# A change to a kernel

A Trainium2 kernel in raw Bass. Each change is traced through the code before it is run; then its result is given, and at the end why.

## The inputs

From the reference program:

~~~python
kernel_name = 'mk_seq_preln_d1_jaxref_r8_e99c20'
~~~

The reference program's inputs, by name, type and shape:

~~~text
L0_attn_hidden_size: float32 [2, 1024, 512]
L0_attn_Wq_c: float32 [192, 512]
L0_attn_bq_c: float32 [192]
L0_attn_Wq_up: float32 [6144, 192]
L0_attn_bq_up: float32 [6144]
L0_attn_Wkv_c: float32 [128, 512]
L0_attn_bkv_c: float32 [128]
L0_attn_Wkv_up: float32 [8192, 64]
L0_attn_bkv_up: float32 [8192]
L0_attn_Wo: float32 [512, 128]
L0_attn_bo: float32 [512]
L0_ffn_k0: bool [512, 512]
L0_ffn_s0: float32 []
L0_ffn_k1: bool [512, 512]
L0_ffn_s1: float32 []
L0_ffn_k2: bool [512, 512]
L0_ffn_s2: float32 []
~~~

## The kernel

This version passes the check below. Parts that the changes do not touch are left out, as marked.

~~~python
from contextlib import ExitStack
import numpy as np
import concourse.bass as bass
from concourse import mybir
F32 = mybir.dt.float32
F32R = mybir.dt.float32r
U8 = mybir.dt.uint8
ACT = mybir.ActivationFunctionType
ALU = mybir.AluOpType
AX = mybir.AxisListType
ds = bass.ds
P = 128
NH = 32
NOPE, ROPE, VH = 128, 64, 128
QHEAD = NOPE + ROPE
QL, KVL = 192, 64
QB = QL - P
HID = 512
KT = HID // P
BATCH, SEQ = 2, 1024
TOK = BATCH * SEQ
TT = TOK // P
BLK = 512
NB = TOK // BLK
UN = BLK // P
KEYT = SEQ // P
NG = NB * NH
EPS = 1e-5
SCALE = float(1.0 / np.sqrt(QHEAD))
EXC = round(HID * 0.8)
INH = float(np.float32(-0.8 / (1.0 - 0.8)))
R_WK, R_BK, R_BQ, R_QR, R_N = 256, 320, 321, 322, 450
HG = 4
def f32(ap):
    return ap.bitcast(F32)
def prepare(nc, dram, keep):
    with ExitStack() as ctx:
        sb = lambda n, s, d=F32: ctx.enter_context(nc.sbuf_tensor(n, s, d))
        ps = lambda n: ctx.enter_context(nc.psum_tensor(n, [P, 512], F32))
        sem = lambda n: ctx.enter_context(nc.semaphore(n))
        raw = [sb(f"raw{i}", [P, HG, R_N]) for i in range(2)]
        full = sb("w_full", [P, HG, 2, P])
        high = sb("w_high", [P, HG, 2, P], F32R)
# ... lines 44 to 53 left out
        eps, ones = sb("eps", [P, 1]), sb("ones", [P, P])
# ... lines 55 to 61 left out
        bias_in, w_in, absorbed, emptied, split_done, const = (
            sem(n) for n in ("bias_in", "w_in", "absorbed", "emptied", "split_done", "const"))
# ... lines 64 to 68 left out
        W = 66
# ... lines 70 to 72 left out
        ident = keep["ident"]
        block = ctx.enter_context(nc.Block())
        @block.gpsimd
        def _(pool):
            for free in (emptied, xnT_ready, proj_out, c_out, split_done, xn_used, *split_out):
                pool.sem_inc(free, 1)
            nc.gpsimd.memset(ident[:], 0.0).then_inc(const, 1)
            nc.gpsimd.memset(ones[:], 1.0).then_inc(const, 1)
            nc.gpsimd.memset(eps[:], EPS).then_inc(const, 1)
            pool.wait_ge(const, 3)
            nc.gpsimd.affine_select(out=ident[:], in_=ident[:], compare_op=ALU.not_equal, fill=1.0, base=0,
                                    pattern=[[-1, P]], channel_multiplier=1).then_inc(const, 1)
        @block.sync
        def _(sp):
            def load(g, i):
                sp.dma_start(raw[i][:], dram["raw"][g].rearrange("p (h c) -> p h c", h=HG)).then_inc(raw_in[i], 16)
            def store(g, i):
                sp.dma_start(dram["weff"][g].rearrange("h p c -> p h c"),
                             f32(split[i][:].rearrange("p h t c -> p h (t c)"))).then_inc(split_out[i], 16)
# ... lines 92 to 182 left out
        def _(dve):
# ... lines 184 to 186 left out
            def link(ins):
                count[0] += 1
                ins.then_inc(done, 1)
                dve.wait_ge(done, count[0])
            dve.wait_ge(bias_in, 16)
            link(v.tensor_scalar(keep["beff"][KVL:P, :], bqr[KVL:P, :], SCALE, None, ALU.mult))
            per = 4
            with dve.Fori(0, groups // 2) as g2:
                for i in range(2):
# ... lines 196 to 212 left out
                    v.tensor_tensor(split[i][QB:P, :, 2, :], full[QB:P, :, 1, :], f32(high[QB:P, :, 1, :]),
                                    ALU.subtract).then_inc(split_done, 1)
            for t in range(TT):
                if t % UN == 0:
# ... lines 217 to 221 left out
            dve.wait_ge(std_done, 1)
            v.reciprocal(rstd[:], std[:]).then_inc(step, 1)
            dve.wait_ge(step, 2 * TT + 1)
            with dve.Fori(0, TT // 2) as t2:
                for i in range(2):
# ... lines 227 to 229 left out
                    v.tensor_scalar(xn[i][:], x_all[:, ds(t, 1), :].rearrange("p o d -> p (o d)"),
                                    mv[:, ds(t, 1), 0], rstd[:, ds(t, 1)], ALU.subtract, ALU.mult).then_inc(xn_ready, 1)
            with dve.Fori(0, NB) as n:
                tok = ds(n * BLK, BLK)
                for j, (src, rows, hi, lo) in enumerate(((kvf, P, "kvTH", "kvTL"), (qaf, P, "qaH", "qaL"), (qbf, QB, "qbH", "qbL"))):
                    dve.wait_ge(proj_out, 3 * n + j + 2)
                    v.tensor_copy(keep[hi][:, tok], src[:]).then_inc(step, 1)
                    dve.wait_ge(step, 2 * TT + 1 + 4 * n + j + 1)
                    v.tensor_tensor(keep[lo][0:rows, tok], src[0:rows, :], f32(keep[hi][0:rows, tok]), ALU.subtract)
                dve.wait_ge(c_done, n + 1)
                v.tensor_copy(keep["c_all"][:, ds(n * NH * UN, NH * UN)].rearrange("p (h u) -> p u h", h=NH),
                              psD[:, 0:UN * NH].rearrange("p (u h) -> p u h", u=UN)).then_inc(c_out, 1)
                dve.wait_ge(n_done, n + 1)
                four = psN[:, 0:UN * KVL].rearrange("p (u c) -> p u c", u=UN)
                v.tensor_copy(keep["kvn"][:, ds(UN * n, UN), 0:KVL], four).then_inc(step, 1)
                dve.wait_ge(step, 2 * TT + 1 + 4 * n + 4)
                v.tensor_tensor(keep["kvn"][:, ds(UN * n, UN), KVL:P], four, f32(keep["kvn"][:, ds(UN * n, UN), 0:KVL]),
                                ALU.subtract).then_inc(c_out, 1)
class Counts:
    @staticmethod
    def filled(g, k):
        if isinstance(g, int):
            if g == -1:
                return 1
            if g == 0:
                return k
            if g == NG - 1 and k > 6:
                return 10 * g + k - 2
            if g == NG:
                return 10 * g + (k - 2 if k < 2 else 0)
        return 10 * g + k - 1
    @staticmethod
    def emptied(g, k):
        if isinstance(g, int):
            if g == -1:
                return 1
            if g == NG or (g == NG - 1 and k > 6):
                return 9 * g + k - 1
        return 9 * g + k
def attention(nc, dram, keep):
    with ExitStack() as ctx:
        sb = lambda n, s, d=F32: ctx.enter_context(nc.sbuf_tensor(n, s, d))
        sem = lambda n: ctx.enter_context(nc.semaphore(n))
        weff = [sb(f"weff{i}", [P, 3, P], F32R) for i in range(2)]
        wv = [sb(f"wv{i}", [P, VH]) for i in range(2)]
        qeH = [sb(f"qeH{i}", [P, BLK], F32R) for i in range(2)]
        qeL = [sb(f"qeL{i}", [P, BLK], F32R) for i in range(2)]
        prob = [sb(f"prob{i}", [P, SEQ]) for i in range(2)]
        PTH = [sb(f"PTH{i}", [P, KEYT, BLK], F32R) for i in range(2)]
        PTL = [sb(f"PTL{i}", [P, KEYT, BLK], F32R) for i in range(2)]
        onorm, rsum_b = sb("onorm", [P, BLK]), sb("rsum_b", [P, BLK])
        mx, shift = sb("mx", [P, 2 * UN]), sb("shift", [P, 2 * UN])
        rs, rinv = sb("rs", [P, 2 * UN]), sb("rinv", [P, UN])
        bv, ones = sb("bv", [NH, VH]), sb("ones_row", [NH, BLK])
        S = ctx.enter_context(nc.psum_tensor("S", [P, 2, SEQ], F32))
        X = ctx.enter_context(nc.psum_tensor("X", [P, 2, BLK], F32))
        O = ctx.enter_context(nc.psum_tensor("O", [P, BLK], F32))
        V = ctx.enter_context(nc.psum_tensor("V", [P, BLK], F32))
        weff_in = [sem(f"weff_in{i}") for i in range(2)]
        wv_in = [sem(f"wv_in{i}") for i in range(2)]
        names = ("bv_in", "ones_set", "scores_ready", "max_ready", "shift_ready", "probs_ready", "x_filled",
                 "high_out", "low_out", "recip_ready", "recip_out", "pv_done", "onorm_ready", "wv_done",
                 "vsum_ready", "vsum_out")
        (bv_in, ones_set, scores_ready, max_ready, shift_ready, probs_ready, x_filled, high_out, low_out,
         recip_ready, recip_out, pv_done, onorm_ready, wv_done, vsum_ready, vsum_out) = (sem(n) for n in names)
        ident = keep["ident"]
        filled, emptied = Counts.filled, Counts.emptied
        block = ctx.enter_context(nc.Block())
        def steps(eng, body, after=0):
            for b in range(NB):
                for h in (0, 1):
                    body(b * NH + h, b, h, h)
                with eng.Fori(1, NH // 2 - 1) as pair:
                    for par in range(2):
                        body(b * NH + 2 * pair + par, b, 2 * pair + par, par)
                for h in (NH - 2, NH - 1):
                    body(b * NH + h, b, h, h % 2)
            for g in range(NG, NG + after):
                body(g, NB, g - NG, g % 2)
        def exists(g):
            return not isinstance(g, int) or 0 <= g < NG
        def half(g, par):
            return g // 2 if isinstance(g, int) else (g - par) // 2
        def last_unit_events(g):
            return [(g, k, UN - 1, k) for k in (0, 1)]
        @block.sync
        def _(sp):
            sp.dma_start(bv[:], dram["bv"]).then_inc(bv_in, 16)
            def load(g, h, par):
                if not isinstance(g, int) or g >= 2:
                    sp.wait_ge(x_filled, filled(g - 3, 6))
                sp.dma_start(f32(weff[par][:].rearrange("p t c -> p (t c)")), dram["weff_h"][h]).then_inc(weff_in[par], 16)
            for b in range(NB):
                for h in range(4):
                    load(b * NH + h, h, h % 2)
                with sp.Fori(2, NH // 2) as pair:
                    for par in range(2):
                        load(b * NH + 2 * pair + par, 2 * pair + par, par)
        @block.gpsimd
        def _(pool):
            nc.gpsimd.memset(ones[:], 1.0).then_inc(ones_set, 1)
            def load(g, h, par):
                if not isinstance(g, int) or g >= 2:
                    pool.wait_ge(wv_done, g - 1)
                pool.dma_start(wv[par][:], dram["wv"][h]).then_inc(wv_in[par], 16)
            for b in range(NB):
                for h in range(2):
                    load(b * NH + h, h, h)
                with pool.Fori(1, NH // 2) as pair:
                    for par in range(2):
                        load(b * NH + 2 * pair + par, 2 * pair + par, par)
        @block.tensor
        def _(pe):
            mm = nc.tensor.matmul
            def project_queries(g, b, par, turn, k):
                pe.wait_ge(weff_in[par], 16 * turn)
                tok = slice(b * BLK, (b + 1) * BLK)
                out = X[:, 0, :]
                w = weff[par]
                mm(out, w[:, 0, :], keep["qaH"][:, tok], start=True, stop=False)
                mm(out, w[:, 0, :], keep["qaL"][:, tok], start=False, stop=False)
                mm(out, w[:, 1, :], keep["qaH"][:, tok], start=False, stop=False)
                mm(out, w[:, 2, :], keep["qbH"][:, tok], start=False, stop=False)
                mm(out, w[0:QB, 2, :], keep["qbL"][0:QB, tok], start=False, stop=True).then_inc(x_filled, 1)
            def transposes(g, unit, k, part):
                for j in range(4):
                    last = nc.tensor.transpose(X[:, k % 2, j * P:(j + 1) * P],
                                               prob[unit % 2][:, (4 * part + j) * P:(4 * part + j + 1) * P], ident[:])
                last.then_inc(x_filled, 1)
            project_queries(0, 0, 0, 1, 6)
            def body(g, b, h, par):
                on = exists(g)
                batch = b // 2
                def scores(u):
                    if u == 0:
                        pe.wait_ge(low_out, emptied(g - 1, 6))
                    if not isinstance(g, int) or 4 * g + u >= 2:
                        pe.wait_ge(probs_ready, 4 * g + u - 1)
                    q = slice(u * P, (u + 1) * P)
                    for c in range(2):
                        keys = slice(batch * SEQ + c * BLK, batch * SEQ + (c + 1) * BLK)
                        out = S[:, u % 2, c * BLK:(c + 1) * BLK]
                        mm(out, qeH[par][:, q], keep["kvTH"][:, keys], start=True, stop=False)
                        mm(out, qeH[par][:, q], keep["kvTL"][:, keys], start=False, stop=False)
                        last = mm(out, qeL[par][:, q], keep["kvTH"][:, keys], start=False, stop=True)
                    last.then_inc(scores_ready, 1)
                def pv(first, last_):
                    kb = ((b * NH + h - 1) // NH if isinstance(h, int) else b) // 2
                    for n in range(first, last_):
                        kt, src = n // 2, (PTH, PTL)[n % 2]
                        ins = mm(O[:], keep["kvn"][:, kb * KEYT + kt, :], src[1 - par][:, kt, :],
                                 start=(n == 0), stop=(n == 2 * KEYT - 1))
                    if last_ == 2 * KEYT:
                        ins.then_inc(pv_done, 1)
                before = exists(g - 1) and not (isinstance(g, int) and g == 0)
                if on:
                    scores(0)
                if before:
                    pe.wait_ge(probs_ready, 4 * g)
                    pe.wait_ge(low_out, emptied(g - 1, 8))
                    transposes(g, UN - 1, 0, 0)
                    if isinstance(g, int) and g == 1:
                        pe.wait_ge(low_out, emptied(0, 7))
                    else:
                        pe.wait_ge(recip_out, g - 1)
                    transposes(g, UN - 1, 1, 1)
                if on:
                    scores(1)
                    pe.wait_ge(probs_ready, 4 * g + 1)
                    pe.wait_ge(low_out, emptied(g - 1, 6) if isinstance(g, int) and g == 0 else emptied(g, 0))
                    transposes(g, 0, 2, 0)
                    if before:
                        pe.wait_ge(low_out, emptied(g, 1))
                    transposes(g, 0, 3, 1)
                if isinstance(h, int) and h == 1 and on:
                    pe.wait_ge(bv_in, 16)
                    pe.wait_ge(ones_set, 1)
                    if b:
                        product(g, b, h, par)
                        pe.wait_ge(vsum_out, b)
                    mm(V[:], bv[:], ones[:], start=True, stop=False)
                elif not isinstance(g, int) or g >= 2:
                    product(g, b, h, par)
                if before:
                    if not isinstance(g, int) or g >= 2:
                        pe.wait_ge(onorm_ready, g - 1)
                    pe.wait_ge(low_out, emptied(g, 1))
                    pv(0, 5)
                if on:
                    scores(2)
                    pe.wait_ge(probs_ready, 4 * g + 2)
                    pe.wait_ge(low_out, emptied(g, 2))
                    transposes(g, 1, 4, 0)
                    pe.wait_ge(low_out, emptied(g, 3))
                    transposes(g, 1, 5, 1)
                    if exists(g + 1):
                        nb, turn = (b, half(g, par) + 1 + par) if not isinstance(g, int) else ((g + 1) // NH, (g + 1) // 2 + 1)
                        pe.wait_ge(low_out, emptied(g, 4))
                        project_queries(g + 1, nb, 1 - par, turn, 6)
                if before:
                    pv(5, 10)
                if on:
                    scores(3)
                    pe.wait_ge(probs_ready, 4 * g + 3)
                    pe.wait_ge(low_out, emptied(g, 5))
                    if exists(g + 1):
                        transposes(g, 2, 7, 0)
                        pe.wait_ge(low_out, emptied(g, 6))
                        transposes(g, 2, 8, 1)
                    else:
                        transposes(g, 2, 7, 0)
                        transposes(g, 2, 8, 1)
                if before:
                    pv(10, 16)
                    pe.wait_ge(recip_ready, g)
                    pe.wait_ge(low_out, emptied(g, 7 if on else 1))
                    for u in range(UN):
                        last = nc.tensor.transpose(X[:, 1, u * P:(u + 1) * P], rinv[:, u:u + 1].to_broadcast([P, P]), ident[:])
                    last.then_inc(x_filled, 1)
            def product(g, b, h, par):
                pe.wait_ge(wv_in[par], 16 * half(g, par))
                pe.wait_ge(onorm_ready, g - 1)
                end = isinstance(h, int) and h == 1
                ins = mm(V[:], wv[par][:], onorm[:], start=False, stop=end)
                ins.then_inc(wv_done, 1)
            steps(pe, body, after=2)
        @block.scalar
        def _(act):
            def high(g, k, out):
                act.wait_ge(x_filled, filled(g, k))
                nc.scalar.activation(out, X[:, k % 2, :].rearrange("p (k c) -> p k c", k=4), ACT.Copy).then_inc(high_out, 1)
            def high_q(g, h, par, k=6):
                act.wait_ge(x_filled, filled(g, k))
                nc.scalar.activation(qeH[par][:], X[:, 0, :], ACT.Identity, bias=keep["beff"][:, ds(h, 1)]).then_inc(high_out, 1)
            high_q(-1, 0, 0)
            def body(g, b, h, par):
                on, before = exists(g), exists(g - 1) and not (isinstance(g, int) and g == 0)
                def exp(u):
                    col = par * UN + u
                    act.wait_ge(shift_ready, 4 * g + u + 1)
                    nc.scalar.activation(prob[u % 2][:], S[:, u % 2, :], ACT.Exp, bias=shift[:, col:col + 1],
                                         accum_out=rs[:, col:col + 1]).then_inc(probs_ready, 1)
                def pt(u, part, p):
                    return PTH[p][:, 4 * part:4 * part + 4, u * P:(u + 1) * P]
                if not isinstance(g, int) or g >= 2:
                    act.wait_ge(x_filled, filled(g - 1, 9))
                    if not isinstance(g, int) or g >= 3:
                        act.wait_ge(onorm_ready, g - 2)
                    nc.scalar.activation(rsum_b[:], X[:, 1, :], ACT.Copy).then_inc(recip_out, 1)
                if before:
                    for part in range(2):
                        high(g, part, pt(UN - 1, part, 1 - par))
                if on:
                    exp(0)
                    if not isinstance(g, int) or g >= 2:
                        act.wait_ge(pv_done, g - 1)
                    for part in range(2):
                        high(g, 2 + part, pt(0, part, par))
                    exp(1)
                    for part in range(2):
                        high(g, 4 + part, pt(1, part, par))
                    if exists(g + 1):
                        nh = h + 1 if not isinstance(g, int) else (h + 1) % NH
                        high_q(g, nh, 1 - par)
                    exp(2)
                    for part in range(2):
                        high(g, 7 + part, pt(2, part, par))
                    exp(3)
            steps(act, body, after=2)
        @block.vector
        def _(dve):
            v = nc.vector
            def low(g, k, u, part, p):
                dve.wait_ge(high_out, emptied(g, k))
                at = (slice(None), slice(4 * part, 4 * part + 4), slice(u * P, (u + 1) * P))
                v.tensor_tensor(PTL[p][at], X[:, k % 2, :].rearrange("p (k c) -> p k c", k=4), f32(PTH[p][at]),
                                ALU.subtract).then_inc(low_out, 1)
            def low_q(g, h, par):
                dve.wait_ge(high_out, emptied(g, 6))
                v.scalar_tensor_tensor(out=qeL[par][:], in0=X[:, 0, :], scalar=keep["beff"][:, ds(h, 1)],
                                       in1=f32(qeH[par][:]), op0=ALU.add, op1=ALU.subtract).then_inc(low_out, 1)
            low_q(-1, 0, 0)
            def body(g, b, h, par):
                on, before = exists(g), exists(g - 1) and not (isinstance(g, int) and g == 0)
                def maximum(u):
                    col = par * UN + u
                    bias = keep["c_all"][:, ds((b * NH + h) * UN + u, 1)]
                    dve.wait_ge(scores_ready, 4 * g + u + 1)
                    v.reduce_max(mx[:, col:col + 1], S[:, u % 2, :], AX.X).then_inc(max_ready, 1)
                    dve.wait_ge(max_ready, 4 * g + u + 1)
                    v.scalar_tensor_tensor(out=shift[:, col:col + 1], in0=mx[:, col:col + 1], scalar=bias, in1=bias,
                                           op0=ALU.add, op1=ALU.subtract, reverse1=True).then_inc(shift_ready, 1)
                if not isinstance(g, int) or g >= 2:
                    dve.wait_ge(pv_done, g - 1)
                    dve.wait_ge(recip_out, g - 1)
                    if not isinstance(g, int) or g >= 3:
                        dve.wait_ge(wv_done, g - 2)
                    v.tensor_tensor(onorm[:], O[:], rsum_b[:], ALU.mult).then_inc(onorm_ready, 1)
                if on:
                    maximum(0)
                if before:
                    for part in range(2):
                        low(g, part, UN - 1, part, 1 - par)
                    dve.wait_ge(probs_ready, 4 * g)
                    v.reciprocal(rinv[:], rs[:, (1 - par) * UN:(2 - par) * UN]).then_inc(recip_ready, 1)
                if on:
                    maximum(1)
                    for part in range(2):
                        low(g, 2 + part, 0, part, par)
                if isinstance(h, int) and h == 1 and b:
                    dve.wait_ge(wv_done, b * NH)
                    v.tensor_copy(keep["vsum"][:, (b - 1) * BLK:b * BLK], V[:]).then_inc(vsum_out, 1)
                if on:
                    maximum(2)
                    for part in range(2):
                        low(g, 4 + part, 1, part, par)
                    if exists(g + 1):
                        nh = h + 1 if not isinstance(g, int) else (h + 1) % NH
                        low_q(g, nh, 1 - par)
                    maximum(3)
                    for part in range(2):
                        low(g, 7 + part, 2, part, par)
            steps(dve, body, after=2)
def feed_forward(nc, dram, keep):
    with ExitStack() as ctx:
        sb = lambda n, s, d=F32: ctx.enter_context(nc.sbuf_tensor(n, s, d))
        sem = lambda n: ctx.enter_context(nc.semaphore(n))
# ... lines 557 to 560 left out
        row, row2 = sb("row", [P, KT]), sb("row2", [P, KT, 2])
# ... lines 562 to 569 left out
        B = [ctx.enter_context(nc.psum_tensor(f"B{i}", [P, 512], F32)) for i in range(4)]
# ... lines 571 to 574 left out
        ident = keep["ident"]
        MM = 20
        block = ctx.enter_context(nc.Block())
        @block.sync
        def _(sp):
            sp.dma_start(wo[:], dram["woT"]).then_inc(c_in, 16)
            sp.dma_start(bo[:], dram["bo"].partition_broadcast(P)).then_inc(c_in, 16)
            for j in range(3):
                sp.dma_start(kraw[:, j], dram[f"k{j}"].rearrange("(k p) n -> p k n", p=P)).then_inc(c_in, 16)
                sp.dma_start(sc[:, j:j + 1], dram[f"s{j}"].partition_broadcast(P)).then_inc(c_in, 16)
            with sp.Fori(0, NB) as n:
                sp.wait_ge(stored, 16 * n + 1)
                sp.dma_start(x1[:], dram["x"][ds(n * BLK, BLK), :].rearrange("(t p) d -> p t d", p=P)).then_inc(x_in, 16)
                sp.wait_ge(y_done, UN * n + UN + 1)
                sp.dma_start(dram["out"][ds(n * BLK, BLK), :].rearrange("(t p) d -> p t d", p=P), y[:]).then_inc(stored, 16)
            sp.wait_ge(stored, 16 * NB + 1)
        @block.gpsimd
        def _(pool):
            for free in (stored, y_done, mm_done):
                pool.sem_inc(free, 1)
            nc.gpsimd.memset(row[:], 1.0).then_inc(const, 1)
            nc.gpsimd.memset(eps[:], EPS).then_inc(const, 1)
            pool.wait_ge(const, 2)
            nc.gpsimd.affine_select(out=row[:], in_=row[:], compare_op=ALU.is_ge, fill=INH, base=EXC - 1,
                                    pattern=[[-P, KT]], channel_multiplier=-1).then_inc(const, 1)
# ... lines 600 to 632 left out
        def _(act):
            act.wait_ge(const, 4)
            with act.Fori(0, NB) as n:
                act.wait_ge(mm_done, 1 + MM * n)
                nc.scalar.activation(vs[:], keep["vsum"][:, ds(n * BLK, BLK)], ACT.Copy).then_inc(vs_ready, 1)
                act.wait_ge(stats, 2 * UN * n + 2 * UN)
                nc.scalar.activation(std[:], mv[:, :, 1], ACT.Sqrt, bias=eps[:]).then_inc(std_done, 1)
                for k in range(KT):
                    act.wait_ge(mm_done, 1 + MM * n + UN + k + 1)
                    nc.scalar.activation(aH[0][:, k, :], B[k][:], ACT.Copy).then_inc(high_in, 1)
                for i in range(2 * KT):
                    layer, m = divmod(i, KT)
                    act.wait_ge(mm_done, 1 + MM * n + 8 + i + 1)
                    if i >= 2:
                        act.wait_ge(split_h, 2 * KT * n + i - 1)
                    nc.scalar.activation(hf[m % 2][:], B[m][:], ACT.Relu, scale=sc2[:, layer:layer + 1]).then_inc(relu_done, 1)
# ... lines 649 to 696 left out
def layer(nc, dram):
    with ExitStack() as ctx:
        sb = lambda n, s, d=F32: ctx.enter_context(nc.sbuf_tensor(n, s, d))
        keep = {
            "ident": sb("ident", [P, P]), "beff": sb("beff", [P, NH]), "c_all": sb("c_all", [P, NG * UN]),
            "kvTH": sb("kvTH", [P, TOK], F32R), "kvTL": sb("kvTL", [P, TOK], F32R),
            "kvn": sb("kvn", [P, TT, P], F32R),
            "qaH": sb("qaH", [P, TOK], F32R), "qaL": sb("qaL", [P, TOK], F32R),
            "qbH": sb("qbH", [P, TOK], F32R), "qbL": sb("qbL", [P, TOK], F32R),
            "vsum": sb("vsum", [P, TOK]),
        }
        prepare(nc, dram, keep)
        attention(nc, dram, keep)
        feed_forward(nc, dram, keep)
# ... lines 711 to 735 left out
def kernel(**inputs):
# ... lines 737 to 740 left out
    dram = {n: nc.dram_tensor("in_" + n, v.shape, mybir.dt.from_np(v.dtype), kind="ExternalInput").ap()
            for n, v in arrays.items()}
    dram["out"] = nc.dram_tensor("out", (TOK, HID), F32, kind="ExternalOutput").ap()
    dram["weff"] = nc.dram_tensor("weff_scratch", (NH // HG, HG, P, 3 * P), F32, kind="Internal").ap()
    dram["weff_h"] = dram["weff"].rearrange("g h p c -> (g h) p c")
    layer(nc, dram)
# ... lines 747 to 749 left out
~~~

## The check

Each version is built for the chip and then run in the instruction-level simulator with its race detector on. The run must end, and the outputs must be finite and agree with the reference within bounds. A version can fail by a data race, a semaphore race, a deadlock, NaN or inf, wrong values, a read of memory that it has not written, or a refusal by the build. The simulator fills memory that was never written with NaN and refuses most reads of bytes that still belong to an earlier tile.

## Change 1, to the kernel above

~~~diff
--- before.py
+++ after.py
@@ -245,27 +245,15 @@
                 dve.wait_ge(step, 2 * TT + 1 + 4 * n + 4)
                 v.tensor_tensor(keep["kvn"][:, ds(UN * n, UN), KVL:P], four, f32(keep["kvn"][:, ds(UN * n, UN), 0:KVL]),
                                 ALU.subtract).then_inc(c_out, 1)
-class Counts:
-    @staticmethod
-    def filled(g, k):
-        if isinstance(g, int):
-            if g == -1:
-                return 1
-            if g == 0:
-                return k
-            if g == NG - 1 and k > 6:
-                return 10 * g + k - 2
-            if g == NG:
-                return 10 * g + (k - 2 if k < 2 else 0)
-        return 10 * g + k - 1
-    @staticmethod
-    def emptied(g, k):
-        if isinstance(g, int):
-            if g == -1:
-                return 1
-            if g == NG or (g == NG - 1 and k > 6):
-                return 9 * g + k - 1
-        return 9 * g + k
+def event(g, k):
+    if isinstance(g, int):
+        if g == -1:
+            return 1
+        if g == NG or (g == NG - 1 and k > 6):
+            return 9 * g + k - 3
+    return 9 * g + k - 2
+def bank(g, k, par):
+    return event(g, k) % 2 if isinstance(g, int) else (par + k) % 2
 def attention(nc, dram, keep):
     with ExitStack() as ctx:
         sb = lambda n, s, d=F32: ctx.enter_context(nc.sbuf_tensor(n, s, d))
@@ -274,12 +262,12 @@
         wv = [sb(f"wv{i}", [P, VH]) for i in range(2)]
         qeH = [sb(f"qeH{i}", [P, BLK], F32R) for i in range(2)]
         qeL = [sb(f"qeL{i}", [P, BLK], F32R) for i in range(2)]
-        prob = [sb(f"prob{i}", [P, SEQ]) for i in range(2)]
+        prob = [sb(f"prob{i}", [P, SEQ]) for i in range(UN)]
         PTH = [sb(f"PTH{i}", [P, KEYT, BLK], F32R) for i in range(2)]
         PTL = [sb(f"PTL{i}", [P, KEYT, BLK], F32R) for i in range(2)]
-        onorm, rsum_b = sb("onorm", [P, BLK]), sb("rsum_b", [P, BLK])
-        mx, shift = sb("mx", [P, 2 * UN]), sb("shift", [P, 2 * UN])
-        rs, rinv = sb("rs", [P, 2 * UN]), sb("rinv", [P, UN])
+        onorm = sb("onorm", [P, BLK])
+        recip_row = [sb(f"recip_row{i}", [P, BLK]) for i in range(2)]
+        mx, shift, rs, recip = (sb(n, [P, 2 * UN]) for n in ("mx", "shift", "rs", "recip"))
         bv, ones = sb("bv", [NH, VH]), sb("ones_row", [NH, BLK])
         S = ctx.enter_context(nc.psum_tensor("S", [P, 2, SEQ], F32))
         X = ctx.enter_context(nc.psum_tensor("X", [P, 2, BLK], F32))
@@ -287,15 +275,14 @@
         V = ctx.enter_context(nc.psum_tensor("V", [P, BLK], F32))
         weff_in = [sem(f"weff_in{i}") for i in range(2)]
         wv_in = [sem(f"wv_in{i}") for i in range(2)]
+        row_in = [sem(f"row_in{i}") for i in range(2)]
         names = ("bv_in", "ones_set", "scores_ready", "max_ready", "shift_ready", "probs_ready", "x_filled",
-                 "high_out", "low_out", "recip_ready", "recip_out", "pv_done", "onorm_ready", "wv_done",
-                 "vsum_ready", "vsum_out")
+                 "high_out", "low_out", "recip_ready", "recip_out", "pv_done", "onorm_ready", "wv_done", "vsum_out")
         (bv_in, ones_set, scores_ready, max_ready, shift_ready, probs_ready, x_filled, high_out, low_out,
-         recip_ready, recip_out, pv_done, onorm_ready, wv_done, vsum_ready, vsum_out) = (sem(n) for n in names)
+         recip_ready, recip_out, pv_done, onorm_ready, wv_done, vsum_out) = (sem(n) for n in names)
         ident = keep["ident"]
-        filled, emptied = Counts.filled, Counts.emptied
         block = ctx.enter_context(nc.Block())
-        def steps(eng, body, after=0):
+        def steps(eng, body, after=2):
             for b in range(NB):
                 for h in (0, 1):
                     body(b * NH + h, b, h, h)
@@ -308,248 +295,241 @@
                 body(g, NB, g - NG, g % 2)
         def exists(g):
             return not isinstance(g, int) or 0 <= g < NG
-        def half(g, par):
-            return g // 2 if isinstance(g, int) else (g - par) // 2
-        def last_unit_events(g):
-            return [(g, k, UN - 1, k) for k in (0, 1)]
+        def turns(g, par):
+            return g // 2 + 1 if isinstance(g, int) else (g - par) // 2 + 1
         @block.sync
         def _(sp):
+            def load(g, weights, par):
+                if not isinstance(g, int) or g >= 2:
+                    sp.wait_ge(x_filled, event(g - 3, 6))
+                sp.dma_start(f32(weff[par][:].rearrange("p t c -> p (t c)")), weights).then_inc(weff_in[par], 16)
+            load(0, dram["weff_h"][0], 0)
+            load(1, dram["weff_h"][1], 1)
+            two_on = dram["weff_h"][2:NH]
             sp.dma_start(bv[:], dram["bv"]).then_inc(bv_in, 16)
-            def load(g, h, par):
-                if not isinstance(g, int) or g >= 2:
-                    sp.wait_ge(x_filled, filled(g - 3, 6))
-                sp.dma_start(f32(weff[par][:].rearrange("p t c -> p (t c)")), dram["weff_h"][h]).then_inc(weff_in[par], 16)
-            for b in range(NB):
-                for h in range(4):
-                    load(b * NH + h, h, h % 2)
-                with sp.Fori(2, NH // 2) as pair:
-                    for par in range(2):
-                        load(b * NH + 2 * pair + par, 2 * pair + par, par)
+            def body(g, b, h, par):
+                if exists(g - 1):
+                    last = 1 - par
+                    sp.wait_ge(recip_ready, g)
+                    with nc.allow_non_contiguous_dma(reason="512 numbers, turned from columns into a row"):
+                        sp.dma_start(dram["row"][last].rearrange("(u p) -> p u", p=P),
+                                     recip[:, last * UN:(last + 1) * UN]).then_inc(recip_out, 16)
+                    sp.wait_ge(recip_out, 16 * g)
+                    sp.dma_start(recip_row[last][:], dram["row"][last].partition_broadcast(P)).then_inc(row_in[last], 16)
+                if exists(g + 2):
+                    load(g + 2, two_on[h] if not isinstance(g, int) else dram["weff_h"][(h + 2) % NH], par)
+            steps(sp, body, after=1)
         @block.gpsimd
         def _(pool):
             nc.gpsimd.memset(ones[:], 1.0).then_inc(ones_set, 1)
-            def load(g, h, par):
+            def load(g, b, h, par):
                 if not isinstance(g, int) or g >= 2:
                     pool.wait_ge(wv_done, g - 1)
                 pool.dma_start(wv[par][:], dram["wv"][h]).then_inc(wv_in[par], 16)
-            for b in range(NB):
-                for h in range(2):
-                    load(b * NH + h, h, h)
-                with pool.Fori(1, NH // 2) as pair:
-                    for par in range(2):
-                        load(b * NH + 2 * pair + par, 2 * pair + par, par)
+            steps(pool, load, after=0)
         @block.tensor
         def _(pe):
             mm = nc.tensor.matmul
-            def project_queries(g, b, par, turn, k):
-                pe.wait_ge(weff_in[par], 16 * turn)
+            def free_bank(g, k, par):
+                if not isinstance(g, int) or event(g, k) > 2:
+                    pe.wait_ge(low_out, event(g, k) - 2)
+                return X[:, bank(g, k, par), :]
+            def project_queries(g, par):
+                out = free_bank(g, 6, par)
+                nxt = g + 1
+                pe.wait_ge(weff_in[1 - par], 16 * turns(nxt, 1 - par))
+                b = nxt // NH if isinstance(g, int) else block_now[0]
                 tok = slice(b * BLK, (b + 1) * BLK)
-                out = X[:, 0, :]
-                w = weff[par]
+                w = weff[1 - par]
                 mm(out, w[:, 0, :], keep["qaH"][:, tok], start=True, stop=False)
                 mm(out, w[:, 0, :], keep["qaL"][:, tok], start=False, stop=False)
                 mm(out, w[:, 1, :], keep["qaH"][:, tok], start=False, stop=False)
                 mm(out, w[:, 2, :], keep["qbH"][:, tok], start=False, stop=False)
                 mm(out, w[0:QB, 2, :], keep["qbL"][0:QB, tok], start=False, stop=True).then_inc(x_filled, 1)
-            def transposes(g, unit, k, part):
+            def transposes(g, par, unit, k, part):
+                out = free_bank(g, k, par)
                 for j in range(4):
-                    last = nc.tensor.transpose(X[:, k % 2, j * P:(j + 1) * P],
-                                               prob[unit % 2][:, (4 * part + j) * P:(4 * part + j + 1) * P], ident[:])
+                    last = nc.tensor.transpose(out[:, j * P:(j + 1) * P],
+                                               prob[unit][:, (4 * part + j) * P:(4 * part + j + 1) * P], ident[:])
                 last.then_inc(x_filled, 1)
-            project_queries(0, 0, 0, 1, 6)
+            block_now = [0]
+            project_queries(-1, 1)
             def body(g, b, h, par):
-                on = exists(g)
-                batch = b // 2
+                block_now[0] = b
+                on, one, two = exists(g), exists(g - 1), exists(g - 2)
                 def scores(u):
                     if u == 0:
-                        pe.wait_ge(low_out, emptied(g - 1, 6))
+                        pe.wait_ge(low_out, event(g - 1, 6))
                     if not isinstance(g, int) or 4 * g + u >= 2:
                         pe.wait_ge(probs_ready, 4 * g + u - 1)
                     q = slice(u * P, (u + 1) * P)
                     for c in range(2):
-                        keys = slice(batch * SEQ + c * BLK, batch * SEQ + (c + 1) * BLK)
+                        keys = slice((b // 2) * SEQ + c * BLK, (b // 2) * SEQ + (c + 1) * BLK)
                         out = S[:, u % 2, c * BLK:(c + 1) * BLK]
                         mm(out, qeH[par][:, q], keep["kvTH"][:, keys], start=True, stop=False)
                         mm(out, qeH[par][:, q], keep["kvTL"][:, keys], start=False, stop=False)
                         last = mm(out, qeL[par][:, q], keep["kvTH"][:, keys], start=False, stop=True)
                     last.then_inc(scores_ready, 1)
-                def pv(first, last_):
-                    kb = ((b * NH + h - 1) // NH if isinstance(h, int) else b) // 2
-                    for n in range(first, last_):
+                def pv(back, first, end):
+                    batch = ((g - back) // NH if isinstance(g, int) else b) // 2
+                    for n in range(first, end):
                         kt, src = n // 2, (PTH, PTL)[n % 2]
-                        ins = mm(O[:], keep["kvn"][:, kb * KEYT + kt, :], src[1 - par][:, kt, :],
+                        ins = mm(O[:], keep["kvn"][:, batch * KEYT + kt, :], src[par if back == 2 else 1 - par][:, kt, :],
                                  start=(n == 0), stop=(n == 2 * KEYT - 1))
-                    if last_ == 2 * KEYT:
+                    if end == 2 * KEYT:
                         ins.then_inc(pv_done, 1)
-                before = exists(g - 1) and not (isinstance(g, int) and g == 0)
                 if on:
                     scores(0)
-                if before:
-                    pe.wait_ge(probs_ready, 4 * g)
-                    pe.wait_ge(low_out, emptied(g - 1, 8))
-                    transposes(g, UN - 1, 0, 0)
-                    if isinstance(g, int) and g == 1:
-                        pe.wait_ge(low_out, emptied(0, 7))
-                    else:
-                        pe.wait_ge(recip_out, g - 1)
-                    transposes(g, UN - 1, 1, 1)
+                if one:
+                    pe.wait_ge(probs_ready, 4 * g - 1)
+                    transposes(g, par, 2, 0, 0)
+                if two:
+                    pe.wait_ge(low_out, event(g - 1, 3))
+                    pv(2, 8, 10)
+                if one:
+                    transposes(g, par, 2, 1, 1)
+                if two:
+                    pv(2, 10, 13)
+                    pv(2, 13, 16)
                 if on:
                     scores(1)
+                if one:
+                    pe.wait_ge(probs_ready, 4 * g)
+                    transposes(g, par, 3, 2, 0)
+                if two:
+                    pe.wait_ge(wv_in[par], 16 * turns(g - 2, par))
+                    pe.wait_ge(onorm_ready, g - 1)
+                    mm(V[:], wv[par][:], onorm[:], start=False, stop=isinstance(h, int) and h == 1).then_inc(wv_done, 1)
+                if one:
+                    transposes(g, par, 3, 3, 1)
+                if on:
+                    scores(2)
                     pe.wait_ge(probs_ready, 4 * g + 1)
-                    pe.wait_ge(low_out, emptied(g - 1, 6) if isinstance(g, int) and g == 0 else emptied(g, 0))
-                    transposes(g, 0, 2, 0)
-                    if before:
-                        pe.wait_ge(low_out, emptied(g, 1))
-                    transposes(g, 0, 3, 1)
-                if isinstance(h, int) and h == 1 and on:
-                    pe.wait_ge(bv_in, 16)
-                    pe.wait_ge(ones_set, 1)
-                    if b:
-                        product(g, b, h, par)
-                        pe.wait_ge(vsum_out, b)
-                    mm(V[:], bv[:], ones[:], start=True, stop=False)
-                elif not isinstance(g, int) or g >= 2:
-                    product(g, b, h, par)
-                if before:
+                    transposes(g, par, 0, 4, 0)
+                if one:
                     if not isinstance(g, int) or g >= 2:
                         pe.wait_ge(onorm_ready, g - 1)
-                    pe.wait_ge(low_out, emptied(g, 1))
-                    pv(0, 5)
+                    pe.wait_ge(low_out, event(g, 2))
+                    pv(1, 0, 2)
                 if on:
-                    scores(2)
-                    pe.wait_ge(probs_ready, 4 * g + 2)
-                    pe.wait_ge(low_out, emptied(g, 2))
-                    transposes(g, 1, 4, 0)
-                    pe.wait_ge(low_out, emptied(g, 3))
-                    transposes(g, 1, 5, 1)
-                    if exists(g + 1):
-                        nb, turn = (b, half(g, par) + 1 + par) if not isinstance(g, int) else ((g + 1) // NH, (g + 1) // 2 + 1)
-                        pe.wait_ge(low_out, emptied(g, 4))
-                        project_queries(g + 1, nb, 1 - par, turn, 6)
-                if before:
-                    pv(5, 10)
+                    transposes(g, par, 0, 5, 1)
+                if one:
+                    pv(1, 2, 4)
+                if exists(g + 1) and on:
+                    project_queries(g, par)
                 if on:
                     scores(3)
-                    pe.wait_ge(probs_ready, 4 * g + 3)
-                    pe.wait_ge(low_out, emptied(g, 5))
-                    if exists(g + 1):
-                        transposes(g, 2, 7, 0)
-                        pe.wait_ge(low_out, emptied(g, 6))
-                        transposes(g, 2, 8, 1)
+                    pe.wait_ge(probs_ready, 4 * g + 2)
+                    transposes(g, par, 1, 7, 0)
+                if one:
+                    pv(1, 4, 6)
+                if on:
+                    transposes(g, par, 1, 8, 1)
+                if one:
+                    pv(1, 6, 8)
+                if isinstance(h, int) and h == 1 and on:
+                    if b:
+                        pe.wait_ge(vsum_out, b)
                     else:
-                        transposes(g, 2, 7, 0)
-                        transposes(g, 2, 8, 1)
-                if before:
-                    pv(10, 16)
-                    pe.wait_ge(recip_ready, g)
-                    pe.wait_ge(low_out, emptied(g, 7 if on else 1))
-                    for u in range(UN):
-                        last = nc.tensor.transpose(X[:, 1, u * P:(u + 1) * P], rinv[:, u:u + 1].to_broadcast([P, P]), ident[:])
-                    last.then_inc(x_filled, 1)
-            def product(g, b, h, par):
-                pe.wait_ge(wv_in[par], 16 * half(g, par))
-                pe.wait_ge(onorm_ready, g - 1)
-                end = isinstance(h, int) and h == 1
-                ins = mm(V[:], wv[par][:], onorm[:], start=False, stop=end)
-                ins.then_inc(wv_done, 1)
-            steps(pe, body, after=2)
+                        pe.wait_ge(bv_in, 16)
+                        pe.wait_ge(ones_set, 1)
+                    mm(V[:], bv[:], ones[:], start=True, stop=False)
+            steps(pe, body)
         @block.scalar
         def _(act):
-            def high(g, k, out):
-                act.wait_ge(x_filled, filled(g, k))
-                nc.scalar.activation(out, X[:, k % 2, :].rearrange("p (k c) -> p k c", k=4), ACT.Copy).then_inc(high_out, 1)
-            def high_q(g, h, par, k=6):
-                act.wait_ge(x_filled, filled(g, k))
-                nc.scalar.activation(qeH[par][:], X[:, 0, :], ACT.Identity, bias=keep["beff"][:, ds(h, 1)]).then_inc(high_out, 1)
-            high_q(-1, 0, 0)
+            def high(g, k, par, u, part, p):
+                act.wait_ge(x_filled, event(g, k))
+                nc.scalar.activation(PTH[p][:, 4 * part:4 * part + 4, u * P:(u + 1) * P],
+                                     X[:, bank(g, k, par), :].rearrange("p (k c) -> p k c", k=4), ACT.Copy).then_inc(high_out, 1)
+            def high_q(g, h, par):
+                act.wait_ge(x_filled, event(g, 6))
+                nc.scalar.activation(qeH[1 - par][:], X[:, bank(g, 6, par), :], ACT.Identity,
+                                     bias=keep["beff"][:, ds(h, 1)]).then_inc(high_out, 1)
+            high_q(-1, 0, 1)
             def body(g, b, h, par):
-                on, before = exists(g), exists(g - 1) and not (isinstance(g, int) and g == 0)
+                on, one = exists(g), exists(g - 1)
                 def exp(u):
                     col = par * UN + u
                     act.wait_ge(shift_ready, 4 * g + u + 1)
-                    nc.scalar.activation(prob[u % 2][:], S[:, u % 2, :], ACT.Exp, bias=shift[:, col:col + 1],
+                    nc.scalar.activation(prob[u][:], S[:, u % 2, :], ACT.Exp, bias=shift[:, col:col + 1],
                                          accum_out=rs[:, col:col + 1]).then_inc(probs_ready, 1)
-                def pt(u, part, p):
-                    return PTH[p][:, 4 * part:4 * part + 4, u * P:(u + 1) * P]
-                if not isinstance(g, int) or g >= 2:
-                    act.wait_ge(x_filled, filled(g - 1, 9))
-                    if not isinstance(g, int) or g >= 3:
-                        act.wait_ge(onorm_ready, g - 2)
-                    nc.scalar.activation(rsum_b[:], X[:, 1, :], ACT.Copy).then_inc(recip_out, 1)
-                if before:
-                    for part in range(2):
-                        high(g, part, pt(UN - 1, part, 1 - par))
+                for u in range(2):
+                    if one:
+                        high(g, 2 * u, par, 2 + u, 0, 1 - par)
+                        high(g, 2 * u + 1, par, 2 + u, 1, 1 - par)
+                    if on:
+                        exp(u)
                 if on:
-                    exp(0)
                     if not isinstance(g, int) or g >= 2:
                         act.wait_ge(pv_done, g - 1)
-                    for part in range(2):
-                        high(g, 2 + part, pt(0, part, par))
-                    exp(1)
-                    for part in range(2):
-                        high(g, 4 + part, pt(1, part, par))
+                    high(g, 4, par, 0, 0, par)
+                    high(g, 5, par, 0, 1, par)
+                    exp(2)
                     if exists(g + 1):
-                        nh = h + 1 if not isinstance(g, int) else (h + 1) % NH
-                        high_q(g, nh, 1 - par)
-                    exp(2)
-                    for part in range(2):
-                        high(g, 7 + part, pt(2, part, par))
+                        high_q(g, h + 1 if not isinstance(g, int) else (h + 1) % NH, par)
+                    high(g, 7, par, 1, 0, par)
+                    high(g, 8, par, 1, 1, par)
                     exp(3)
-            steps(act, body, after=2)
+            steps(act, body)
         @block.vector
         def _(dve):
             v = nc.vector
-            def low(g, k, u, part, p):
-                dve.wait_ge(high_out, emptied(g, k))
+            def low(g, k, par, u, part, p):
+                dve.wait_ge(high_out, event(g, k))
                 at = (slice(None), slice(4 * part, 4 * part + 4), slice(u * P, (u + 1) * P))
-                v.tensor_tensor(PTL[p][at], X[:, k % 2, :].rearrange("p (k c) -> p k c", k=4), f32(PTH[p][at]),
+                v.tensor_tensor(PTL[p][at], X[:, bank(g, k, par), :].rearrange("p (k c) -> p k c", k=4), f32(PTH[p][at]),
                                 ALU.subtract).then_inc(low_out, 1)
             def low_q(g, h, par):
-                dve.wait_ge(high_out, emptied(g, 6))
-                v.scalar_tensor_tensor(out=qeL[par][:], in0=X[:, 0, :], scalar=keep["beff"][:, ds(h, 1)],
-                                       in1=f32(qeH[par][:]), op0=ALU.add, op1=ALU.subtract).then_inc(low_out, 1)
-            low_q(-1, 0, 0)
+                dve.wait_ge(high_out, event(g, 6))
+                v.scalar_tensor_tensor(out=qeL[1 - par][:], in0=X[:, bank(g, 6, par), :], scalar=keep["beff"][:, ds(h, 1)],
+                                       in1=f32(qeH[1 - par][:]), op0=ALU.add, op1=ALU.subtract).then_inc(low_out, 1)
+            low_q(-1, 0, 1)
             def body(g, b, h, par):
-                on, before = exists(g), exists(g - 1) and not (isinstance(g, int) and g == 0)
+                on, one, two = exists(g), exists(g - 1), exists(g - 2)
                 def maximum(u):
                     col = par * UN + u
-                    bias = keep["c_all"][:, ds((b * NH + h) * UN + u, 1)]
                     dve.wait_ge(scores_ready, 4 * g + u + 1)
                     v.reduce_max(mx[:, col:col + 1], S[:, u % 2, :], AX.X).then_inc(max_ready, 1)
+                def negated(u):
+                    col = par * UN + u
+                    bias = keep["c_all"][:, ds((b * NH + h) * UN + u, 1)]
                     dve.wait_ge(max_ready, 4 * g + u + 1)
                     v.scalar_tensor_tensor(out=shift[:, col:col + 1], in0=mx[:, col:col + 1], scalar=bias, in1=bias,
                                            op0=ALU.add, op1=ALU.subtract, reverse1=True).then_inc(shift_ready, 1)
-                if not isinstance(g, int) or g >= 2:
-                    dve.wait_ge(pv_done, g - 1)
-                    dve.wait_ge(recip_out, g - 1)
-                    if not isinstance(g, int) or g >= 3:
-                        dve.wait_ge(wv_done, g - 2)
-                    v.tensor_tensor(onorm[:], O[:], rsum_b[:], ALU.mult).then_inc(onorm_ready, 1)
-                if on:
-                    maximum(0)
-                if before:
-                    for part in range(2):
-                        low(g, part, UN - 1, part, 1 - par)
-                    dve.wait_ge(probs_ready, 4 * g)
-                    v.reciprocal(rinv[:], rs[:, (1 - par) * UN:(2 - par) * UN]).then_inc(recip_ready, 1)
-                if on:
-                    maximum(1)
-                    for part in range(2):
-                        low(g, 2 + part, 0, part, par)
+                for u in range(2):
+                    if u == 1 and two:
+                        dve.wait_ge(pv_done, g - 1)
+                        dve.wait_ge(row_in[par], 16 * turns(g - 2, par))
+                        if not isinstance(g, int) or g >= 3:
+                            dve.wait_ge(wv_done, g - 2)
+                        v.tensor_tensor(onorm[:], O[:], recip_row[par][:], ALU.mult).then_inc(onorm_ready, 1)
+                    if on:
+                        maximum(u)
+                    if one:
+                        low(g, 2 * u, par, 2 + u, 0, 1 - par)
+                    if on:
+                        negated(u)
+                    if one:
+                        low(g, 2 * u + 1, par, 2 + u, 1, 1 - par)
+                    if u == 0 and one:
+                        dve.wait_ge(probs_ready, 4 * g)
+                        if not isinstance(g, int) or g >= 3:
+                            dve.wait_ge(recip_out, 16 * (g - 2))
+                        v.reciprocal(recip[:, (1 - par) * UN:(2 - par) * UN],
+                                     rs[:, (1 - par) * UN:(2 - par) * UN]).then_inc(recip_ready, 1)
                 if isinstance(h, int) and h == 1 and b:
                     dve.wait_ge(wv_done, b * NH)
                     v.tensor_copy(keep["vsum"][:, (b - 1) * BLK:b * BLK], V[:]).then_inc(vsum_out, 1)
                 if on:
-                    maximum(2)
-                    for part in range(2):
-                        low(g, 4 + part, 1, part, par)
-                    if exists(g + 1):
-                        nh = h + 1 if not isinstance(g, int) else (h + 1) % NH
-                        low_q(g, nh, 1 - par)
-                    maximum(3)
-                    for part in range(2):
-                        low(g, 7 + part, 2, part, par)
-            steps(dve, body, after=2)
+                    for u in (2, 3):
+                        k = 4 if u == 2 else 7
+                        if u == 3 and exists(g + 1):
+                            low_q(g, h + 1 if not isinstance(g, int) else (h + 1) % NH, par)
+                        maximum(u)
+                        low(g, k, par, u - 2, 0, par)
+                        negated(u)
+                        low(g, k + 1, par, u - 2, 1, par)
+            steps(dve, body)
 def feed_forward(nc, dram, keep):
     with ExitStack() as ctx:
         sb = lambda n, s, d=F32: ctx.enter_context(nc.sbuf_tensor(n, s, d))
@@ -743,6 +723,7 @@
     dram["out"] = nc.dram_tensor("out", (TOK, HID), F32, kind="ExternalOutput").ap()
     dram["weff"] = nc.dram_tensor("weff_scratch", (NH // HG, HG, P, 3 * P), F32, kind="Internal").ap()
     dram["weff_h"] = dram["weff"].rearrange("g h p c -> (g h) p c")
+    dram["row"] = nc.dram_tensor("row_scratch", (2, BLK), F32, kind="Internal").ap()
     layer(nc, dram)
     r = run_bass_kernel_spmd(nc, [{"in_" + n: v for n, v in arrays.items()}], core_ids=[0])
     return r.results[0]["out"].reshape(BATCH, SEQ, HID)
~~~

### Trace

1. The hunks, in order.
- `Counts` becomes `event(g, k)` and `bank(g, k, par)`: one numbering for `x_filled`, `high_out` and `low_out`, with the X bank taken from its parity.
- `prob` goes from 2 to 4 buffers. `rsum_b` becomes `recip_row[2]`, `rinv` becomes `recip` [P,8], and `row_in[2]` is added.
- sync: the reciprocals travel through DRAM `row`. `weff` is loaded two heads ahead.
- pool: the `wv` loads run through `steps`.
- PE: units 2 and 3 are transposed one step late, PV is split over two steps, and `V` takes the product of head g-2.
- ACT and DVE: reordered to match, with `negated` apart from `maximum`.
- kernel: a (2,512) Internal tensor `row` is added.

2. Event numbers. The start gives 1. Step 0 has k=4..8, giving 2..6. Step 1 k=0 gives 9+0-2=7. A middle step g=40 gives 358..366, and step 41 starts at 367. Step 127 gives k=0..5 as 1141..1146, has no k=6, and gives k=7,8 as 9·127+7-3=1147 and 1148. Step 128 k=0 gives 1152-3=1149, and k=3 gives 1152. PE, ACT and DVE each walk k=0,1,2,3,4,5,6,7,8, so the three counters agree.

3. Is the symbolic bank right? 9g+k-2 has the parity of g+k, and g has the parity of `par` since NH is even, so `(par + k) % 2` matches. The int cases use `event % 2`, which absorbs the shift after event 1146. `free_bank` waits `low_out >= event-2`, the bank's previous use. `low` itself waited for `high_out`, so both readers are gone. Event 3 waits for 1. This closes X against a bank collision.

4. Scores and probabilities. `scores(u)` waits `probs_ready 4g+u-1`, the exp two units back on the same half of S. That exp followed `shift_ready`, which followed the reduction. `prob[0]` and `prob[1]` are transposed at k=4,5 and k=7,8 after counts 4g+1 and 4g+2. `prob[2]` and `prob[3]` are transposed in the next step after 4g-1 and 4g. Overwrites: exp(2) of step g follows ACT's wait for k=5, past k=0,1 on PE; exp(3) follows k=8; exp(0) and exp(1) follow the previous step's k=4..8. The Trainium skill's page on TensorE says matmuls complete in program order, so these counts cover the reads.

5. Could a cycle form? At middle step g, PE does scores(0), fills k=0 and k=1, ends PV of g-2, then does scores(1), k=2, the product, k=3, scores(2) and k=4. DVE does max(0), low 0, negated(0), low 1, the reciprocal, onorm, max(1). ACT does high 0, 1, exp(0), high 2, 3, exp(1).
- The fill k=1 needs low 8 of g-1, already reachable.
- The product needs onorm, which needs `pv_done g-1`, issued before it.
- scores(2) needs exp(0), which needs negated(0) and fill 1. Both are earlier.
- k=4 needs low 2, after max(1), whose scores(1) are out.
- k=6 needs low 4, k=7 needs low 5, k=8 needs `low_q`, which DVE runs before max(3).
- scores(3) needs exp(1), which needs negated(1) after low 2.

No cycle.

6. PV. n=0..7 reads kt 0..3 of head g-1 after `event(g, 2)`, the last part-0 piece (unit 3). n=8..15 reads kt 4..7 one step later after `event(g-1, 3)`. Step 129 waits for event(128,3)=1152, which exists. The parity choice `par if back == 2 else 1 - par` fits, and the int batch `(g - back) // NH // 2` gives the old batch at step 64. In loops h>=2, so `b // 2` holds. O stays open across steps but owns its bank, so the other `start=True` flags do not clear its bits, per the Trainium skill's PSUM page. Restart waits `onorm_ready g-1`.

7. Are PTH and PTL overwritten early? The k=4 write at step g targets `PTH[par]`, last used by head g-2. ACT waits `pv_done g-1`, which PE reaches before scores(1). PTL follows through `high_out`. Closed.

8. Row path. At sync step g, `recip_ready g` is the reciprocal of head g-1. The store increments `recip_out` to 16g, sync waits for the full 16g, and only then broadcasts. That is the full-count wait the Trainium skill's DMA page asks for before a dependent DMA. The store view `(u p) -> p u` puts query u·128+p in its place, matching O's columns, with the non-contiguous form allowed explicitly. The SBUF side steps partitions only in dim 0.

9. Can `recip` or `recip_row` be reused too soon? The reciprocal at step g waits `recip_out 16*(g-2)`, the store of head g-3 from the same columns. The broadcast at step g overwrites the row read by onorm at step g-1. The product at step g-1 waited for that onorm, and scores(2) after it released DVE's max(2), before the reciprocal that gates the store. DVE also waited for `row_in` there, so the earlier broadcast had finished reading DRAM. `row_in[par]` expects 16·((g-2)//2+1): 16 at g=2 and g=3, 1024 at g=129. Sync with `after=1` supplies head 127 at step 128. Only one increment per parity is in flight.

10. Weights. `load(G)` waits `event(G-3, 6)`, the projection of G-2: event 1 for G=2. Projection waits `turns(g+1, 1-par)`: 16 for head 1, 32 for heads 2 and 3. `two_on[h]` has 30 rows, and symbolic h=2..29 reaches heads 4..31. The int form gives 2, 3, 0, 1. The last load is head 127. `wv` load G waits `wv_done G-1`, the product of G-2, and the product waits on the matching turn.

11. V. The bias is written at the end of step 1. The first product is at step 2. At step 33, head 31 takes `wv_done` to 32, DVE copies, and PE restarts V only after `vsum_out 1`. At step 129 the count is 128 = NB·NH, DVE copies block 3, and `on` prevents a restart. `onorm` is rewritten only after `wv_done g-2`, head g-3. Closed.

12. Remaining operands. `rs` of head g-1 is complete at `probs_ready 4g`; its columns are next written by an exp whose shift follows that reciprocal. onorm has one PSUM input. `negated` waits `max_ready`. Banks: S 4, X 2, O 1, V 1, total 8. SBUF: kept 68,224 plus 103,040 here gives 171,264 bytes, well under about 208 KiB. The left-out lines of prepare and feed_forward are untouched.

13. Weighing. No fault was found on any schedule. The riskiest new access is the broadcast into `recip_row`, closed by `sp.wait_ge(recip_out, 16 * g)` ahead of it and by `row_in` at DVE. Residual doubt lies in the builder's treatment of the 4-byte scattered store and counts up to 2048. The forecast is a pass.

Verdict before the run: it passes the check (chance of passing: 87 in 100).

### Result

The version passed the check.

## Why change 1 passed

A near version failed with a data race:

~~~text
RaceCondition: Single-core race (core 0)
WRITE(PTH1) without proper synchronization with prior op READ(PTH1) which is PE instruction #10252, but this WRITE is only synchronized with PE instructions through #10243.
Prior Instruction I-3869 :  PE Matmult out=[dt.float32@O_set:[[512, 128], [1, 512]]] in=[dt.float32r@PTH1_set+2048:[[4096, 128], [1, 512]], dt.float32r@kvn_set+1536:[[2048, 128], [1, 128]]] start_tensor_calc=False stop_tensor_calc=False tile_size=(128, 128) tile_position=(0, 0) 
[cut]
~~~

From that version to this one:

~~~diff
--- before.py
+++ after.py
@@ -385,4 +385,5 @@
                     transposes(g, par, 2, 0, 0)
                 if two:
+                    pe.wait_ge(low_out, event(g - 1, 3))
                     pv(2, 8, 10)
                 if one:
~~~

The place closest to breaking is the drain step g=129, where `pv(2, 8, 10)` runs with no `scores` and no `transposes` before it.

In steps 2 to 127, `scores(0)` waits for `event(g - 1, 6)`, beyond `event(g - 1, 3)`. At g=128, `free_bank` for k=0 waits for 1147, beyond 1144. At g=129 neither runs. The previous step waited only for `event(128, 2)` = 1151, so only `pe.wait_ge(low_out, event(g - 1, 3))`, 1152, covers the last piece.

The near version lacked that line. Its read `PTH1_set+2048` is kt 4 of `PTH[1]`, and `kvn_set+1536` is tile 12, so this is n=8 of head 127. The write is likely ACT's `high` for k=3 of step 128: unit 3, part 1, into `PTH[1]`. It waits for `x_filled` 1152, which covers PE through the last k=3 transpose. Eight matmuls, `pv(1, 0, 2)` to `pv(1, 6, 8)`, then precede n=8, which fits #10243 and #10252 if waits are not numbered. PE could read before ACT wrote.

The rule comes from the code and the message: the consumer must wait for a count that covers the producer. `low_out` covers both PTH and PTL, since `low` waits for `high_out`.

The trace in hindsight. The forecast was right. Step 6 decided it: `event(g-1, 3)` guards kt 4..7, and "Step 129 waits for event(128,3)=1152, which exists" is the needed wait. It did not say that the earlier steps have other cover and this one does not. Step 13 ranked the `recip_row` broadcast as the riskiest access, while the near run broke at the wait of step 6. Its doubts about the 4-byte scattered store and counts up to 2048 are settled for the build and the simulator only; a chip was not run. Step 12 took the left-out lines of prepare and feed_forward as untouched, which the diff supports.

To carry over. When a pipeline is split over more steps, check each consumer's wait again in the drain steps, where the scores and transposes whose waits covered it in the steady state no longer run.
